# Loading the expert weights during the last attention windows: SBUF overlay order, QK slot rotation, phase barrier and the start of the FFN phase

A Trainium2 kernel in raw Bass, reviewed for correctness before it was run.

## The reference

~~~python
import numpy as np
import jax
import jax.numpy as jnp
def _softmax(x, axis=-1):
    return jax.nn.softmax(x, axis=axis)
def _gelu(x):
    return jax.nn.gelu(x, approximate=True)
def _silu(x):
    return jax.nn.silu(x)
def _sigmoid(x):
    return jax.nn.sigmoid(x)
def _layernorm(x, axis=-1, eps=1e-05):
    m = jnp.mean(x, axis=axis, keepdims=True)
    v = jnp.var(x, axis=axis, keepdims=True)
    return (x - m) / jnp.sqrt(v + eps)
def _scatter_add(tgt, idx, src, axis=0):
    return tgt.at[idx].add(src)
def _segment_sum(src, seg, n):
    return jax.ops.segment_sum(src, seg, n)
kernel_name = 'mk_adaln_d1_jaxref_r4_bd6188'
def setup_inputs(seed: int=0):
    np.random.seed(seed)
    _w = jnp.asarray
    def _L0_attn_setup():
        import jax, jax.numpy as jnp
        import numpy as np
        D_MODEL = 256
        N_HEADS = 16
        SEQ_LEN = 512
        BATCH = 4
        D_HEAD = D_MODEL // N_HEADS
        key = jax.random.key(seed)
        ks = jax.random.split(key, 5)
        s = 1.0 / np.sqrt(D_MODEL)
        x = jax.random.normal(ks[0], (BATCH, SEQ_LEN, D_MODEL), dtype=jnp.float32)
        W_qkv = jax.random.uniform(ks[1], (3 * D_MODEL, D_MODEL), jnp.float32, -s, s)
        b_qkv = jax.random.uniform(ks[2], (3 * D_MODEL,), jnp.float32, -s, s)
        W_o = jax.random.uniform(ks[3], (D_MODEL, D_MODEL), jnp.float32, -s, s)
        b_o = jax.random.uniform(ks[4], (D_MODEL,), jnp.float32, -s, s)
        return {'x': x, 'W_qkv': W_qkv, 'b_qkv': b_qkv, 'W_o': W_o, 'b_o': b_o}
    _L0_attn_in = _L0_attn_setup()
    def _L0_ffn_setup():
        import jax, jax.numpy as jnp
        import numpy as np
        D_MODEL, D_FF, N_EXPERTS, TOP_K = (256, 512, 8, 2)
        B, S = (2, 512)
        key = jax.random.key(seed)
        k1, k2, k3, k4 = jax.random.split(key, 4)
        scale = 0.02
        return {'x': jax.random.normal(k1, (B, S, D_MODEL), dtype=jnp.float32), 'gate_w': jax.random.normal(k2, (D_MODEL, N_EXPERTS), dtype=jnp.float32) * scale, 'w1': jax.random.normal(k3, (N_EXPERTS, D_MODEL, D_FF), dtype=jnp.float32) * scale, 'w2': jax.random.normal(k4, (N_EXPERTS, D_FF, D_MODEL), dtype=jnp.float32) * scale}
    _L0_ffn_in = _L0_ffn_setup()
    _L0_c = _w((lambda *s: np.random.randn(*s).astype(np.float32) * 0.05)(4, 256))
    _L0_wmod = _w((lambda *s: np.random.randn(*s).astype(np.float32) * 0.05)(256, 6 * 256) * 256 ** (-0.5))
    _d = {'L0_attn_x': _L0_attn_in['x'], 'L0_attn_W_qkv': _L0_attn_in['W_qkv'], 'L0_attn_b_qkv': _L0_attn_in['b_qkv'], 'L0_attn_W_o': _L0_attn_in['W_o'], 'L0_attn_b_o': _L0_attn_in['b_o'], 'L0_ffn_gate_w': _L0_ffn_in['gate_w'], 'L0_ffn_w1': _L0_ffn_in['w1'], 'L0_ffn_w2': _L0_ffn_in['w2'], 'L0_c': _L0_c, 'L0_wmod': _L0_wmod}
    _x0 = _d['L0_attn_x']
    _d['L0_attn_x'] = jax.random.normal(jax.random.fold_in(jax.random.key(seed), 1), (4, 1024, 256), dtype=_x0.dtype)
    del _x0
    return _d
def reference(L0_attn_x, L0_attn_W_qkv, L0_attn_b_qkv, L0_attn_W_o, L0_attn_b_o, L0_ffn_gate_w, L0_ffn_w1, L0_ffn_w2, L0_c, L0_wmod):
    def _L0_attn_ref(x, W_qkv, b_qkv, W_o, b_o):
        import jax, jax.numpy as jnp
        import numpy as np
        D_MODEL = 256
        N_HEADS = 16
        SEQ_LEN = 512
        BATCH = 4
        D_HEAD = D_MODEL // N_HEADS
        b, t, d = x.shape
        qkv = x @ W_qkv.T + b_qkv
        qkv = qkv.reshape(b, t, 3, N_HEADS, D_HEAD)
        Q, K, V = jnp.moveaxis(qkv, 2, 0)
        Q = Q.transpose(0, 2, 1, 3)
        K = K.transpose(0, 2, 1, 3)
        V = V.transpose(0, 2, 1, 3)
        scores = jnp.einsum('bhqd,bhkd->bhqk', Q, K) / np.sqrt(D_HEAD)
        causal = jnp.triu(jnp.full((t, t), -jnp.inf, dtype=scores.dtype), k=1)
        attn = jax.nn.softmax(scores + causal, axis=-1)
        O = jnp.einsum('bhqk,bhkd->bhqd', attn, V)
        O = O.transpose(0, 2, 1, 3).reshape(b, t, d)
        return O @ W_o.T + b_o
    def _L0_ffn_ref(x, gate_w, w1, w2):
        import jax, jax.numpy as jnp
        import numpy as np
        D_MODEL, D_FF, N_EXPERTS, TOP_K = (256, 512, 8, 2)
        B, S = (2, 512)
        router_logits = jnp.einsum('bsd,de->bse', x, gate_w)
        top_logits, top_idx = jax.lax.top_k(router_logits, TOP_K)
        top_w = jax.nn.softmax(top_logits, axis=-1)
        combine = jnp.sum(jax.nn.one_hot(top_idx, N_EXPERTS, dtype=x.dtype) * top_w[..., None], axis=-2)
        h = jax.nn.silu(jnp.einsum('bsd,edf->ebsf', x, w1))
        y = jnp.einsum('ebsf,efd->ebsd', h, w2)
        out = jnp.einsum('ebsd,bse->bsd', y, combine)
        return out
    x = L0_attn_x
    mod = (_silu(L0_c) @ L0_wmod).reshape(L0_c.shape[0], 6, 1, -1)
    sa, ca, ga, sb, cb, gb = (mod[:, 0], mod[:, 1], mod[:, 2], mod[:, 3], mod[:, 4], mod[:, 5])
    ga = (2 * (ga >= 0) - 1) * jnp.maximum(jnp.abs(ga), 0.25)
    gb = (2 * (gb >= 0) - 1) * jnp.maximum(jnp.abs(gb), 0.25)
    h = _layernorm(x, axis=-1) * (1 + ca) + sa
    x = x + ga * _L0_attn_ref(h, L0_attn_W_qkv, L0_attn_b_qkv, L0_attn_W_o, L0_attn_b_o)
    h = _layernorm(x, axis=-1) * (1 + cb) + sb
    x = x + gb * _L0_ffn_ref(h, L0_ffn_gate_w, L0_ffn_w1, L0_ffn_w2)
    return x
_drawn_inputs = setup_inputs
def setup_inputs(seed=0):
    import zlib
    import numpy as np
    out = dict(_drawn_inputs(seed))
    spreads = {}
    factors = {'L0_attn_W_qkv': 7.467,
     'L0_attn_b_qkv': 8.0,
     'L0_attn_W_o': 5.903,
     'L0_attn_b_o': 21.513,
     'L0_ffn_gate_w': 4.912,
     'L0_ffn_w1': 4.274,
     'L0_ffn_w2': 4.233,
     'L0_c': 3.062,
     'L0_wmod': 3.011}
    for name, (base, spread) in spreads.items():
        noise = np.random.default_rng([zlib.crc32(name.encode()), seed]).standard_normal(out[name].shape)
        drawn = base * np.exp(spread * noise) if base else spread * noise
        out[name] = jnp.asarray(drawn.astype(out[name].dtype))
    for name, factor in factors.items():
        out[name] = (out[name] * factor).astype(out[name].dtype)
    return out
~~~

## The kernel before

This version passed the check below.

Parts that the change does not touch are left out, as marked.

~~~python
from contextlib import ExitStack
import concourse.bass as bass
from concourse import mybir
F32 = mybir.dt.float32
FR = mybir.dt.float32r
BF16 = mybir.dt.bfloat16
I32 = mybir.dt.int32
U32 = mybir.dt.uint32
ACT = mybir.ActivationFunctionType
ALU = mybir.AluOpType
AX = mybir.AxisListType
B, T, D, H = 4, 1024, 256, 16
NT = T // 128
E, FF = 8, 512
NG = 4 * B
NEG = -1.0e30
EPS = 1e-5
NW = 24
SEGS = ((0, 3), (3, 4))
NTILES = tuple(((b1 - b0) * T * 2 + E * 127) // 128 for b0, b1 in SEGS)
class Sem:
    def __init__(self, handle, step=1):
        self.h, self.n, self.step = handle, 0, step
class Queues:
    def __init__(self):
        self.q = {e: [] for e in ("sync", "gpsimd", "scalar", "vector", "tensor")}
    def put(self, eng, fn, waits=(), sig=None):
        if sig is not None:
            sig.n += sig.step
        self.q[eng].append((tuple(w for w in waits if w is not None), fn, sig))
        return None if sig is None else (sig, sig.n)
    def play(self, name, eng):
        seen = {}
        for waits, fn, sig in self.q[name]:
            for s, v in waits:
                if v > seen.get(s, 0):
                    eng.wait_ge(s.h, v)
                    seen[s] = v
            if fn is None:
# ... lines 40 to 43 left out
def adaln_block(nc, x, wqkvT, b_qk, b_v, woT, b_o, gate_w, w1, w2, cT, wmod, iota, out):
    ctx = ExitStack()
    Q = Queues()
    def sem(name, step=1):
        return Sem(ctx.enter_context(nc.semaphore(name)), step)
    def sb(name, shape, dt=F32, c=None):
        return (c or ctx).enter_context(nc.sbuf_tensor(name, shape, dt))
    def ps(name, shape, c=None):
        return (c or ctx).enter_context(nc.psum_tensor(name, shape, F32))
    with ctx:
        ident = sb("ident", [128, 128])
        X = sb("X", [128, B * NT, D])
        GB = sb("GB", [128, B, D])
        MOD = sb("MOD", [128, 8, B])
        SBB = sb("SBB", [128, B, D])
        CBB = sb("CBB", [128, B, D])
        LG = sb("LG", [128, B * NT, E])
        V8 = sb("V8", [128, B * NT, 8])
        I8 = sb("I8", [128, B * NT, 8], U32)
        IF = sb("IF", [128, B * NT, 2])
        TW = sb("TW", [128, 2, B * NT])
        OH = sb("OH", [128, 2, B * NT, E], BF16)
        OM = sb("OM", [128, B * NT, E], BF16)
        CC = sb("CC", [128, 25, E])
        TI = sb("TI", [128, E], I32)
        TC = sb("TC", [128, E + 1])
        TF = sb("TF", [128, E])
        DS = sb("DS", [128, 2, B * NT], U32)
        TQ = sb("TQ", [1, 64])
        TE = sb("TE", [1, len(SEGS), 64], I32)
        IO = sb("IO", [128, 64])
        LOW = sb("LOW", [128, 128], BF16)
        ONE = sb("ONE", [128, 128], BF16)
        hT = sb("hT", [128, 2, T])
        XN = sb("XN", [128, 4, D])
        H2 = XN[:, 0:2, :].rearrange("p a (k n) -> p (a k) n", k=2)
        BNS = sb("BNS", [128, 2, 6])
        MV = sb("MV", [128, B * NT, 2])
        RS = sb("RS", [128, B * NT])
        RT = sb("RT", [128, B * NT])
        VE = sb("VE", [128, B * NT])
        GW = sb("GW", [128, 2, E])
        att = ExitStack()
        identb = sb("identb", [128, 128], BF16, att)
        MT = sb("MT", [128, 128], BF16, att)
        MK = sb("MK", [128, 512], BF16, att)
        W = sb("W", [128, 2, 768], F32, att)
        WO = sb("WO", [128, 2, D], F32, att)
        GA = sb("GA", [128, B, D], F32, att)
        BQ = sb("BQ", [128, 4], F32, att)
        BV = sb("BV", [128, D], F32, att)
        BO = sb("BO", [128, D], F32, att)
        CS = sb("CS", [128, 2, B], F32, att)
        CB = XN[:, 0, :].rearrange("p (k n) -> p k n", k=2)
        V = sb("V", [128, 2, NT, H, 17], F32, att)
        SF = sb("SF", [128, 2, 512], F32, att)
        SP = sb("SP", [128, 3, 2, T], BF16, att)
        QK = sb("QK", [128, 3, 4, 2, T], BF16, att)
        PR = sb("PR", [128, 5, 2, 512], F32, att)
        OS = sb("OS", [128, 2, T], F32, att)
        OP = sb("OP", [128, 2, T], F32, att)
        LP = sb("LP", [128, T], F32, att)
        JK = sb("JK", [128, 2, 512], BF16, att)
        MXA = sb("MXA", [128, 2, 4, 8], F32, att)
        MXF = sb("MXF", [128, 2, 4, 4], F32, att)
        CR = sb("CR", [128, 4, 8], F32, att)
        CP = sb("CP", [128, 3, 4, 8], BF16, att)
        CT = sb("CT", [96, 2, 128], BF16, att)
        LC = sb("LC", [128, 64], F32, att)
        TM = sb("TM", [128, 2, D], F32, att)
        GBO = TM[:, 0, :]
        WM = PR[:, 0:3, :, :].rearrange("p a b n -> p (a b n)").rearrange("p (k n) -> p k n", k=2)
        att.close()
        ffn = ExitStack()
        W1 = sb("W1", [128, E, 2, FF], F32, ffn)
        W2 = sb("W2", [128, E, 4, D], F32, ffn)
        XL = sb("XL", [128, 4, D], F32, ffn)
        XT = sb("XT", [128, 2, 2, 128], F32, ffn)
        HS = sb("HS", [128, 2, FF], F32, ffn)
        HT = sb("HT", [128, 2, 4, 128], F32, ffn)
        YO = sb("YO", [128, 4, D], F32, ffn)
        YG = sb("YG", [128, 3, 2, D], F32, ffn)
        XR = sb("XR", [128, 3, D], F32, ffn)
        AC = sb("AC", [128, 3, D], F32, ffn)
        ffn.close()
        PX = ps("PX", [128, 512])
        pat = ExitStack()
        PS = [ps(f"PS{i}", [128, 512], pat) for i in range(3)]
        PM = [ps(f"PM{i}", [128, 512], pat) for i in range(3)]
        PO = ps("PO", [128, 512], pat)
        pat.close()
        pff = ExitStack()
        PXT = ps("PXT", [128, 4, 128], pff)
        PH = [ps(f"PH{i}", [128, 512], pff) for i in range(2)]
        PHT = [ps(f"PHT{i}", [128, 4, 128], pff) for i in range(2)]
        PY = [ps(f"PY{i}", [128, 512], pff) for i in range(2)]
        pff.close()
        CD = nc.dram_tensor("CD", [NG, 96, 128], BF16).ap()
        SD = nc.dram_tensor("SD", [2 * B, 3, 2, 128, T], BF16).ap()
        LD = nc.dram_tensor("LD", [2 * B, 8, T], F32).ap()
        X2 = nc.dram_tensor("X2", [B, T, D], F32).ap()
        XS = [nc.dram_tensor(f"XS{i}", [128 * n, D], F32).ap() for i, n in enumerate(NTILES)]
        YS = [nc.dram_tensor(f"YS{i}", [128 * n, D], F32).ap() for i, n in enumerate(NTILES)]
        LR = nc.dram_tensor("LR", [2 * B, 8, T], F32).ap()
# ... lines 148 to 175 left out
        s_pool = sem("s_pool")
        def act(fn, waits=()):
            return Q.put("scalar", fn, waits, s_act)
        def dve(fn, waits=()):
            return Q.put("vector", fn, waits, s_dve)
        def pool(fn, waits=()):
            return Q.put("gpsimd", fn, (*waits, (s_pool, s_pool.n)), s_pool)
        def pe(fn, waits=(), sig=None):
            return Q.put("tensor", fn, waits, sig)
        def dma(out_, in_, waits, sig):
            return Q.put("sync", lambda e: e.dma_start(out_, in_), waits, sig)
        t_xl = [dma(X[:, 0:NT, :], x[0].rearrange("(t p) d -> p t d", p=128), (), s_x[0])]
        dma(CS[:, :, :], cT.rearrange("(k p) b -> p k b", p=128), (), s_ld[0])
# ... lines 189 to 194 left out
        for b in range(1, B):
            t_xl.append(dma(X[:, b * NT:(b + 1) * NT, :], x[b].rearrange("(t p) d -> p t d", p=128), (), s_x[b]))
        t_gw = dma(GW[:, :, :], gate_w.rearrange("(k p) n -> p k n", p=128), (), s_ld[2])
        def select(m, op, fill, base, step, mult, w):
            return pool(lambda e: e.affine_select(out=m, in_=m, compare_op=op, fill=fill, base=base,
                                                  pattern=[[step, 128]], channel_multiplier=mult), (w,))
        t = pool(lambda e: e.memset(ident[:, :], 0.0))
        t_id = select(ident[:, :], ALU.not_equal, 1.0, 0, -1, 1, t)
        t = pool(lambda e: e.memset(identb[:, :], 0.0))
        select(identb[:, :], ALU.not_equal, 1.0, 0, -1, 1, t)
        t = pool(lambda e: e.memset(MT[:, :], 0.0))
        select(MT[:, :], ALU.is_ge, NEG, 0, 1, -1, t)
        t = pool(lambda e: e.memset(MK[:, :], 0.0))
        t_const = select(MK[:, 384:512], ALU.is_ge, NEG, 0, -1, 1, t)
        pool(lambda e: e.memset(V[:, :, :, :, 16:17], 1.0))
        for r in range(3):
            t_pad = pool(lambda e, r=r: e.memset(QK[96:128, r, :, 1, :], -1.0))
        t = pool(lambda e: e.memset(ONE[:, :], 1.0))
        t = pool(lambda e: e.memset(LOW[:, :], 1.0), (t,))
        t_low = select(LOW[:, :], ALU.is_ge, 0.0, -1, 1, -1, t)
        t_io = dma(IO[:, :], iota.partition_broadcast(128), (), s_ld[3])
        t = pool(lambda e: e.memset(TM[:, :, :], 0.0))
        for i, n in enumerate(NTILES):
            t_zero = dma(XS[i].rearrange("(a p) n -> p a n", p=128),
                         TM[:, 0:1, :].broadcast_to([128, n, D]), (t,), s_z)
        t_cs = act(lambda e: e.activation(CS[:, :, :], CS[:, :, :], ACT.Silu), (t_c0,))
        px_free = [None]
        for i, col in enumerate((0, 128, 256, 384, 768, 896, 1024, 1152)):
            for k in range(2):
                t = pe(lambda e, i=i, k=k, col=col: e.matmul(
# ... lines 225 to 232 left out
        bns_t = [None, None]
        def norm_tile_stats(n, waits):
            k = n % 2
            t = dve(lambda e: e.bn_stats(BNS[:, k, :], X[:, n, :]), (*waits, bns_t[k]))
            bns_t[k] = dve(lambda e: e.bn_aggr(MV[:, n, :], BNS[:, k, :]), (t,))
            return bns_t[k]
        def norm_rstd(n0, n1, t):
# ... lines 240 to 250 left out
            return t
        def norm_tile(b, n, waits):
            return dve(lambda e: e.tensor_scalar(XN[:, n % 4, :], X[:, b * NT + n, :],
                                                 MV[:, b * NT + n, 0:1], RS[:, b * NT + n:b * NT + n + 1],
                                                 ALU.subtract, ALU.mult), waits)
        st = {"xn_free": None, "hT_free": None}
        def turn(b, k, half, t_xn, px, px_busy, shift, gain):
# ... lines 258 to 297 left out
        def items_norm(b):
            def tiles(half):
                def go():
                    for n in range(4 * half, 4 * half + 4):
# ... lines 302 to 309 left out
        def item_stats(b0, b1):
            def go():
                for n in range(b0 * NT, b1 * NT):
                    t = norm_tile_stats(n, (t_xl[n // NT],))
                    if b0 > 0 and n % 4 == 3:
                        yield 1
                st["stats"] = norm_rstd(b0 * NT, b1 * NT, t)
            return go
        def item_v(b, tp):
            def go():
                for j in range(2):
                    n = 2 * tp + j
                    for k in range(2):
                        t = pe(lambda e, n=n, j=j, k=k: e.matmul(
                            PX[:, j * 256:(j + 1) * 256], hT[:, k, n * 128:(n + 1) * 128], W[:, k, 512:768],
                            start=(k == 0), stop=(k == 1)), (t_hT[b], last_px[0], t_w),
                            s_px if (j, k) == (1, 1) else None)
                st["hT_v"] = t
                last_px[0] = dve(lambda e: e.tensor_tensor(
                    V[:, b % 2, 2 * tp:2 * tp + 2, :, 0:16],
                    PX[:, :].rearrange("p (t h d) -> p t h d", t=2, h=H),
                    BV[:, :].rearrange("p (h d) -> p h d", h=H).unsqueeze(1).broadcast_to([128, 2, H, 16]),
                    ALU.add), (t, v_free.get(b - 2)))
                t_v[b] = last_px[0]
            return go
        def item_qk(u, which, half):
            b, c = divmod(u, 2)
            def go():
                for k in range(2):
                    t = pe(lambda e, k=k: e.matmul(
                        PX[:, :], W[:, k, which * 256 + c * 128:which * 256 + (c + 1) * 128],
                        hT[:, k, half * 512:(half + 1) * 512], start=(k == 0), stop=(k == 1)),
                        (t_hT[b], last_px[0], t_w), s_px if k == 1 else None)
                st["hT_free"] = t
                sl = slice(half * 512, (half + 1) * 512)
# ... lines 345 to 347 left out
                free = t_spd.get(u - 1)
                q = SF[:, f, :]
                last_px[0] = t = act(lambda e: e.activation(q, PX[:, :], ACT.Identity, bias=bias), (t, sf_free[f]))
                for n in range(2):
                    yield 1
                    part = SP[:, n, which, sl]
                    rest = q if n == 0 else SP[:, 2, which, sl]
                    t = dve(lambda e, part=part: e.tensor_copy(part, q), (t, free))
                    t = pool(lambda e, part=part, rest=rest: e.tensor_tensor(rest, q, part, ALU.subtract), (t,))
                sf_free[f] = t
                if (which, half) == (1, 1):
                    t_spd[u] = Q.put("gpsimd", lambda e: e.dma_start(
                        SD[u].rearrange("a w p t -> p (a w) t"), SP[:, :, :, :].rearrange("p a w t -> p (a w) t")),
                        (t,), s_sp)
            return go
        def replicate(g):
            r, u, gi = g % 3, g // 2, g % 4
            free = t_stfree.get(g - 3)
            t0 = pool(lambda e: e.memset(QK[96:128, r, :, 0, :], 0.0), (free,))
            r0 = 64 * (gi % 2)
            for n in range(6):
                for which, part in ((0, (0, 0, 0, 1, 1, 2)[n]), (1, (0, 1, 2, 0, 1, 0)[n])):
                    t_rep[g] = dma(QK[16 * n:16 * n + 16, r, :, which, :],
                                   SD[u, part, which, r0:r0 + 64, :].rearrange("(h r) t -> r h t", r=16),
                                   (t_spd[u], free), s_rep[r])
            t_pads[g] = (t0, t_pad)
        pm_n, pm_free = [0], [None] * 3
        jk_n, jk_t = [0], [None] * 2
        def m_steps(g):
            r, mb = g % 3, g % 2
            steps = []
            for h in range(4):
                for qt in range(8):
                    if qt >= 4:
                        steps.append((h, qt, 0, 4, False))
                        steps.append((h, qt, 4, qt + 1, True))
                    else:
                        steps.append((h, qt, 0, qt + 1, True))
            def mk(h, qt, k0, k1, diag, last):
                n = 128 * (k1 - k0)
                def go():
                    m = pm_n[0] % 3
                    pm_n[0] += 1
                    t = pe(lambda e: e.matmul(PM[m][:, 0:n], QK[:, r, h, 0, qt * 128:(qt + 1) * 128],
                                              QK[:, r, h, 1, k0 * 128:k1 * 128], start=True, stop=True),
                           (t_rep[g], *t_pads[g], pm_free[m]), s_m)
                    if diag:
                        jk = jk_n[0] % 2
                        jk_n[0] += 1
                        jk_t[jk] = pm_free[m] = dve(lambda e: e.tensor_tensor_reduce(
                            JK[:, jk, 0:n], PM[m][:, 0:n], MK[:, 512 - n:512], 1.0, -3.0e38, ALU.add, ALU.max,
                            MXA[:, mb, h, qt:qt + 1]), (t, t_const, t_c.get(g - 2), jk_t[jk]))
                    else:
                        pm_free[m] = dve(lambda e: e.tensor_reduce(MXF[:, mb, h, qt - 4:qt - 3], PM[m][:, 0:n],
                                                                   AX.X, ALU.max), (t,))
                    if last:
                        st["m_last", g] = (t, pm_free[m])
                return go
            return [mk(*s, last=(n == len(steps) - 1)) for n, s in enumerate(steps)]
        def item_c(g):
            r, mb = g % 3, g % 2
            def go():
                t_mm, t_mx = st["m_last", g]
                t = dve(lambda e: e.tensor_tensor(MXA[:, mb, :, 4:8], MXA[:, mb, :, 4:8], MXF[:, mb, :, :],
                                                  ALU.max), (t_mx,))
                src = MXA[:, mb, :, :]
                for n in range(3):
                    t = dve(lambda e, n=n, src=src: e.tensor_copy(CP[:, n, :, :], src), (t, st.get("cp_free")))
                    if n < 2:
                        t = dve(lambda e, n=n, src=src: e.tensor_tensor(CR[:, :, :], src, CP[:, n, :, :],
                                                                        ALU.subtract), (t,))
                        src = CR[:, :, :]
                yield 2
                pxb = PX[:, :].bitcast(BF16)[0:96, 0:128]
                t = st["cp_free"] = pe(lambda e: e.transpose(
                    pxb, CP[:, :, :, :].rearrange("p s h q -> p (s h q)"), identb[:, :]),
                    (t, last_px[0], t_const), s_px)
                last_px[0] = dve(lambda e: e.tensor_copy(CT[:, mb, :], pxb), (t, t_c.get(g - 2)))
                t = dma(CD[g], CT[:, mb, :], (last_px[0],), s_c1)
                t_c[g] = dma(QK[96:99, r, :, 0, :], CD[g].rearrange("(s h q) n -> s h (q n)", s=3, h=4),
                             (t, t_mm), s_c2)
            return go
        n_st = [0]
        ps_free = [None] * 3
        pr_free = [None] * 5
        po_free = [t_po]
        def st_steps(g):
            b, gi, r = g // 4, g % 4, g % 3
            steps, pvs = [], {}
            for f in range(2):
                for j in range(4 * f + 4):
                    for pair in range(2):
                        steps.append((f, j, pair))
            exps = {}
            def score(f, j, pair):
                def go(i):
                    k, slot = n_st[0] % 3, n_st[0] // 2 % 5
                    n_st[0] += 1
                    c0 = 128 * max(0, j - 4 * f)
                    diag = j >= 4 * f
                    h = 2 * pair + i
# ... lines 449 to 452 left out
                    if diag:
                        t = pe(lambda e: e.matmul(
                            PS[k][:, c0:c0 + 128], identb[:, :], MT[:, :], start=False, stop=True,
                            skip_group_check=True), (t_const,), s_st)
                    t_stfree[g] = t
                    ps_free[k] = act(lambda e: e.activation(PR[:, slot, i, c0:512], PS[k][:, c0:512], ACT.Exp,
                                                            scale=0.25), (t, pr_free[slot], st["wm_free"]))
                    exps[f, j, h] = (ps_free[k], slot, c0)
                return go
            def pv(f, j):
                def go():
                    last = j == 4 * f + 3
                    for i in range(4):
                        te, slot, c0 = exps[f, j, i]
                        t = pe(lambda e, i=i, slot=slot, c0=c0: e.matmul(
                            PO[32 * i:32 * i + 17, c0:512], V[:, b % 2, j, 4 * gi + i, :],
                            PR[:, slot, i % 2, c0:512], start=(j == 0), stop=last, skip_group_check=True),
                            (te, t_v[b], po_free[0] if j == 0 else None), s_pv if i == 3 else None)
                    for pr in range(2):
                        pr_free[exps[f, j, 2 * pr][1]] = t
                    v_free[b] = t
                    if last:
                        po_free[0] = act(lambda e: e.activation(OS[:, g % 2, 512 * f:512 * f + 512], PO[:, :],
                                                                ACT.Copy), (t, t_ost.get(g - 2), st["gates"]))
                        st["os", g] = po_free[0]
                return go
            for n, (f, j, pair) in enumerate(steps):
                if pair == 1:
                    pvs[n + 2] = pv(f, j)
            return [score(*s) for s in steps], pvs
        def item_od(g):
            b, gi = g // 4, g % 4
            c = gi // 2
            def go():
                w8 = (st["os", g], op_free[0], st.get(("op", 2 * b + c - 2)))
                for i in range(4):
                    row = 16 * ((4 * gi + i) % 8)
                    dma(OP[row:row + 16, c, :], OS[32 * i:32 * i + 16, g % 2, :], w8, s_od[g % 2])
                h0 = 4 * (gi % 2)
                t_ost[g] = dma(LD[g // 2, h0:h0 + 4, :], OS[16:128:32, g % 2, :], w8, s_od[g % 2])
            return go
        def item_recip(u):
            def go():
                t = dma(LC[:, :], LD[u].rearrange("h (a n) -> (h a) n", a=16), (t_ost[2 * u + 1],), s_l1)
                yield 11
                t = dve(lambda e: e.reciprocal(LC[:, :], LC[:, :]), (t,))
                t = dma(LR[u].rearrange("h (a n) -> (h a) n", a=16), LC[:, :], (t,), s_l1)
                for h in range(8):
                    st["lp"] = dma(LP[16 * h:16 * h + 16, :], LR[u, h, :].partition_broadcast(16),
                                   (t, st.get("lp_free")), s_l2)
            return go
        def item_div(u):
            c = u % 2
            def go():
                st["lp_free"] = st["op"] = st["op", u] = pool(
                    lambda e: e.tensor_tensor(OP[:, c, :], OP[:, c, :], LP[:, :], ALU.mult), (st["lp"],))
            return go
        st["tm"] = t_zero
        def item_out(b, tp):
            def go():
                for j in range(2):
# ... lines 514 to 520 left out
                last_px[0] = t = dve(lambda e: e.tensor_tensor(
                    TM[:, :, :], PX[:, :].rearrange("p (t d) -> p t d", t=2),
                    GA[:, b:b + 1, :].broadcast_to([128, 2, D]), ALU.mult), (t, st["tm"], st["xb", min(b + 1, B - 1)]))
                xs = X[:, b * NT + 2 * tp:b * NT + 2 * tp + 2, :]
                st["tm"] = pool(lambda e: e.tensor_tensor(xs, xs, TM[:, :, :], ALU.add), (t, st["xb", b]))
            return go
        def item_bias(b):
            def go():
                t = pool(lambda e: e.tensor_tensor(GBO, GA[:, b, :], BO[:, :], ALU.mult),
                         (st["gates"], t_w, st["tm"], st.get(("xb", b - 1))))
                xs = X[:, b * NT:(b + 1) * NT, :]
                st["xb", b] = pool(lambda e: e.tensor_tensor(
                    xs, xs, GBO.unsqueeze(1).broadcast_to([128, NT, D]), ALU.add), (t, st["xn"]))
            return go
        t_lg, t_h2, t_route, t_sc = {}, {}, {}, {}
        def item_ln2(b):
            n0 = b * NT
            def go():
                t_x2 = (st["tm"], st["xb", b])
                for n in range(n0, n0 + NT):
                    t = norm_tile_stats(n, t_x2)
                    if n % 4 == 3:
                        yield 1
                ts = norm_rstd(n0, n0 + NT, t)
                t_d = dma(X2[b].rearrange("(t p) d -> p t d", p=128), X[:, n0:n0 + NT, :], t_x2, s_x2[b])
                yield 3
                for tp in range(4):
                    for n in range(n0 + 2 * tp, n0 + 2 * tp + 2):
                        t = dve(lambda e, n=n: e.tensor_scalar(X[:, n, :], X[:, n, :], MV[:, n, 0:1], RS[:, n:n + 1],
                                                               ALU.subtract, ALU.mult), (ts, t_d))
                    xs = X[:, n0 + 2 * tp:n0 + 2 * tp + 2, :]
                    t = pool(lambda e, xs=xs: e.tensor_tensor(
                        xs, xs, CBB[:, b:b + 1, :].broadcast_to([128, 2, D]), ALU.mult), (t, st["cbb"]))
                    t_h2[b, tp] = pool(lambda e, xs=xs: e.tensor_tensor(
                        xs, xs, SBB[:, b:b + 1, :].broadcast_to([128, 2, D]), ALU.add), (t,))
                    yield 1
            return go
        def item_logits(b, tp):
            n0 = b * NT + 2 * tp
            def go():
                for i in range(4):
# ... lines 562 to 574 left out
            return go
        def item_route(s):
            b0, b1 = SEGS[s]
            n0, nt = b0 * NT, (b1 - b0) * NT
# ... lines 579 to 634 left out
            return go
        def item_scatter(s, n):
            def go():
                b = n // NT
                for k in range(2):
                    t_sc[s] = Q.put("gpsimd", lambda e, k=k: e.indirect_dma_start(
                        XS[s], bass.IndirectOffsetOnAxis(ap=DS[:, k, n:n + 1], axis=0), X[:, n, :], None,
                        bounds_check=128 * NTILES[s] - 1, oob_is_err=True),
                        (t_route[s], t_zero, t_h2[b, n % NT // 2]), s_sc[s])
            return go
        maxes = {}
        pending = {}
        now = [0]
        def run(f):
            r = f() if callable(f) else f
            if r is not None:
                n = next(r, None)
                if n is not None:
                    pending.setdefault(now[0] + n, []).append(r)
        for w in range(-3, NG + 1):
            at = {k: [] for k in range(NW + 3)}
            fill = {k: ([], []) for k in range(NW + 3)}
            def place(k, f):
                at[k].append(f)
            g2 = w + 2
            if 0 <= g2 < NG:
                replicate(g2)
            if w >= 1:
                if w % 4 == 1 and w > 4:
                    place(14, item_od(w - 1))
                else:
                    item_od(w - 1)()
                if w % 2 == 0:
                    place(0, item_recip(w // 2 - 1))
                    place(18, item_div(w // 2 - 1))
            if w >= 5 and w % 4 == 1 or w == NG:
                b = (w - 1) // 4 - 1 + (w == NG)
                for tp, k in enumerate((7, 8, 10, 12) if w < NG else (19, 20, 21, 22)):
                    place(k, item_out(b, tp))
            if w >= 5 and w % 4 == 1 and w // 4 - 1 < B - 1:
                place(16, item_ln2(w // 4 - 1))
            if w >= 5 and w % 4 == 2 and w // 4 - 1 < B - 1:
                for tp in range(4):
                    place(9 + 2 * tp, item_logits(w // 4 - 1, tp))
            if w == 14:
                place(20, item_route(0))
            if w == 15:
                for n in range(3 * NT):
                    place(n, item_scatter(0, n))
            if w == -3:
                place(0, item_stats(0, 1))
            if w == -2:
                place(0, item_gates)
                place(10, item_stats(1, B))
            if (w + 3) % 4 == 0 and (w + 3) // 4 < B:
                for k, f in zip((0, 1, 2, 4, 5, 6), items_norm((w + 3) // 4)):
                    place(k, f)
            if (w + 2) % 4 == 0 and (w + 2) // 4 < B:
                place(12, item_bias((w + 2) // 4))
                for tp in range(4):
                    place(2 + 2 * tp, item_v((w + 2) // 4, tp))
# ... lines 696 to 710 left out
            for k in range(NW + 2):
# ... lines 712 to 717 left out
                for f in fill[k][1]:
                    f()
                for f in pending.pop(now[0], []) + at[k]:
                    run(f)
                if k in pvs:
                    pvs[k]()
                if k < NW - 1 or w == NG:
                    now[0] += 1
        t_attn = st["tm"]
        t_allpe = [(s_st, s_st.n), (s_m, s_m.n), (s_pv, s_pv.n), (s_px, s_px.n)]
        t_alleng = [(s_act, s_act.n), (s_dve, s_dve.n), (s_pool, s_pool.n)]
        t_alldma = [(s, s.n) for s in s_rep] + [(s_c1, s_c1.n), (s_c2, s_c2.n), (s_od[0], s_od[0].n), (s_od[1], s_od[1].n), (s_sp, s_sp.n), (s_l1, s_l1.n),
                                                      (s_l2, s_l2.n)]
        bar = t_allpe + t_alleng + t_alldma
        for eng in ("sync", "gpsimd", "scalar", "vector", "tensor"):
            Q.put(eng, None, bar)
        for h in range(2):
            es = slice(4 * h, 4 * h + 4)
            dma(W1[:, es, :, :], w1[es].rearrange("e (k p) f -> p e k f", p=128), (), s_w1)
            t_w1 = dma(W2[:, es, :, :], w2[es].rearrange("e (k p) d -> p e k d", p=128), (), s_w1)
        tiles = [(s, i) for s in range(len(SEGS)) for i in range(NTILES[s])]
        NF = len(tiles)
        xl_free, xt_free, hs_free, ht_free = [None] * 4, [None] * 2, [None] * 2, [None] * 2
        pxt_free, ph_free, pht_free, py_free, yo_free = [None] * 2, [None] * 2, [None] * 2, [None] * 2, [None] * 4
        loads = []
        t_yall = {}
        t_xload, t_xt, t_hs, t_ht = {}, {}, {}, {}
        def f_load(t):
            s, i = tiles[t]
            t_xload[t] = dma(XL[:, t % 4, :], XS[s][128 * i:128 * i + 128, :], (t_sc[s], xl_free[t % 4]), s_xl[t % 4])
        def f_turn_x(t):
            k = t % 2
            for c in range(2):
                w = pe(lambda e, c=c: e.transpose(PXT[:, c, :], XL[:, t % 4, c * 128:(c + 1) * 128], ident[:, :]),
                       (t_xload[t], pxt_free[0]), s_fx if c == 1 else None)
            xl_free[t % 4] = w
            t_xt[t] = pxt_free[0] = act(lambda e: e.activation(XT[:, k, :, :], PXT[:, 0:2, :], ACT.Copy),
                                        (w, xt_free[k]))
        def expert(e, t):
            s, i = tiles[t]
            return e.value_load(TE[0:1, s, i:i + 1], min_val=0, max_val=E - 1)
        def f_up(t):
            k = t % 2
            waits = (t_xt[t], t_w1, ph_free[k], st["te", tiles[t][0]])
            def go(e):
                v = expert(e, t)
                for c in range(2):
                    ins = e.matmul(PH[k][:, :], XT[:, k, c, :],
                                   W1[:, bass.ds(v, 1), c, :].rearrange("p a n -> p (a n)"),
                                   start=(c == 0), stop=(c == 1))
                return ins
            xt_free[k] = w = pe(go, waits, s_fh)
            t_hs[t] = ph_free[k] = act(lambda e: e.activation(HS[:, k, :], PH[k][:, :], ACT.Silu), (w, hs_free[k]))
        def f_turn_h(t):
            k = t % 2
            for c in range(4):
                w = pe(lambda e, c=c: e.transpose(PHT[k][:, c, :], HS[:, k, c * 128:(c + 1) * 128], ident[:, :]),
                       (t_hs[t], pht_free[k]), s_ft if c == 3 else None)
            hs_free[k] = w
            t_ht[t] = pht_free[k] = dve(lambda e: e.tensor_copy(HT[:, k, :, :], PHT[k][:, :, :]), (w, ht_free[k]))
# ... lines 778 to 793 left out
        def item_gather(s, n):
            def go():
# ... lines 796 to 811 left out
                xr_free[r] = t = dve(lambda e: e.tensor_tensor(AC[:, r, :], AC[:, r, :], XR[:, r, :], ALU.add),
                                     (t, t_x))
                ac_free[r] = dma(out[b, rows, :], AC[:, r, :], (t,), s_out[r])
            return go
        at = {}
        def place_f(k, f):
            at.setdefault(k, []).append(f)
        place_f(0, item_ln2(B - 1))
        for tp in range(4):
            place_f(8 + 2 * tp, item_logits(B - 1, tp))
        place_f(18, item_route(1))
        for n in range(NT):
            place_f(24 + n, item_scatter(1, 3 * NT + n))
        n_a = NTILES[0] + 3
        for n in range(3 * NT):
            place_f(n_a + n, item_gather(0, n))
        for n in range(NT):
            place_f(NF + 3 + n, item_gather(1, 3 * NT + n))
        pending.clear()
        now[0] = 0
        for t in range(3):
            f_load(t)
        f_turn_x(0)
        for t in range(NF + 4 + NT):
            if t + 3 < NF:
                loads.append(t + 3)
            while loads and tiles[loads[0]][0] in t_sc:
                f_load(loads.pop(0))
            if t < NF:
# ... lines 841 to 855 left out
        @block.sync
        def _(eng):
            Q.play("sync", eng)
        @block.gpsimd
        def _(eng):
            Q.play("gpsimd", eng)
        @block.scalar
        def _(eng):
            Q.play("scalar", eng)
        @block.vector
        def _(eng):
            Q.play("vector", eng)
        @block.tensor
        def _(eng):
            Q.play("tensor", eng)
def kernel(**inputs):
# ... lines 872 to 891 left out
    for name, a in src.items():
        a = np.ascontiguousarray(a)
        arrays[f"in_{name}"] = a
        args.append(nc.dram_tensor(f"in_{name}", a.shape, mb.dt.from_np(a.dtype), kind="ExternalInput").ap())
    args.append(nc.dram_tensor("out_0", (4, 1024, 256), mb.dt.float32, kind="ExternalOutput").ap())
# ... lines 897 to 900 left out
~~~

## The change

The attention-phase buffers are reordered so that those which die first lie under the FFN weights. W1 can then be loaded during window `NG - 3` and W2 during window `NG - 1`, instead of after a full barrier. V is split in two and the QK slots are renumbered with `slot_of`, so the last live slot and the last live V stay clear of the weights. The empty window `w == NG` is dropped. Its division and output projection for the last batch move into the FFN loop, and the phase barrier shrinks to the compute semaphores.

~~~diff
--- before.py
+++ after.py
@@ -73,9 +73,8 @@
         TE = sb("TE", [1, len(SEGS), 64], I32)
         IO = sb("IO", [128, 64])
         LOW = sb("LOW", [128, 128], BF16)
         ONE = sb("ONE", [128, 128], BF16)
-        hT = sb("hT", [128, 2, T])
         XN = sb("XN", [128, 4, D])
         H2 = XN[:, 0:2, :].rearrange("p a (k n) -> p (a k) n", k=2)
         BNS = sb("BNS", [128, 2, 6])
         MV = sb("MV", [128, B * NT, 2])
@@ -83,24 +82,26 @@
         RT = sb("RT", [128, B * NT])
         VE = sb("VE", [128, B * NT])
         GW = sb("GW", [128, 2, E])
         att = ExitStack()
+        hT = sb("hT", [128, 2, T], F32, att)
+        W = sb("W", [128, 2, 768], F32, att)
+        SP = sb("SP", [128, 3, 2, T], BF16, att)
+        SF = sb("SF", [128, 2, 512], F32, att)
+        V = [sb("V0", [128, NT, H, 17], F32, att)]
+        QK = sb("QK", [128, 3, 4, 2, T], BF16, att)
+        PR = sb("PR", [128, 5, 2, 512], F32, att)
+        V.append(sb("V1", [128, NT, H, 17], F32, att))
         identb = sb("identb", [128, 128], BF16, att)
         MT = sb("MT", [128, 128], BF16, att)
         MK = sb("MK", [128, 512], BF16, att)
-        W = sb("W", [128, 2, 768], F32, att)
         WO = sb("WO", [128, 2, D], F32, att)
         GA = sb("GA", [128, B, D], F32, att)
         BQ = sb("BQ", [128, 4], F32, att)
         BV = sb("BV", [128, D], F32, att)
         BO = sb("BO", [128, D], F32, att)
         CS = sb("CS", [128, 2, B], F32, att)
         CB = XN[:, 0, :].rearrange("p (k n) -> p k n", k=2)
-        V = sb("V", [128, 2, NT, H, 17], F32, att)
-        SF = sb("SF", [128, 2, 512], F32, att)
-        SP = sb("SP", [128, 3, 2, T], BF16, att)
-        QK = sb("QK", [128, 3, 4, 2, T], BF16, att)
-        PR = sb("PR", [128, 5, 2, 512], F32, att)
         OS = sb("OS", [128, 2, T], F32, att)
         OP = sb("OP", [128, 2, T], F32, att)
         LP = sb("LP", [128, T], F32, att)
         JK = sb("JK", [128, 2, 512], BF16, att)
@@ -205,9 +206,10 @@
         t = pool(lambda e: e.memset(MT[:, :], 0.0))
         select(MT[:, :], ALU.is_ge, NEG, 0, 1, -1, t)
         t = pool(lambda e: e.memset(MK[:, :], 0.0))
         t_const = select(MK[:, 384:512], ALU.is_ge, NEG, 0, -1, 1, t)
-        pool(lambda e: e.memset(V[:, :, :, :, 16:17], 1.0))
+        for v in V:
+            pool(lambda e, v=v: e.memset(v[:, :, :, 16:17], 1.0))
         for r in range(3):
             t_pad = pool(lambda e, r=r: e.memset(QK[96:128, r, :, 1, :], -1.0))
         t = pool(lambda e: e.memset(ONE[:, :], 1.0))
         t = pool(lambda e: e.memset(LOW[:, :], 1.0), (t,))
@@ -325,9 +327,9 @@
                             start=(k == 0), stop=(k == 1)), (t_hT[b], last_px[0], t_w),
                             s_px if (j, k) == (1, 1) else None)
                 st["hT_v"] = t
                 last_px[0] = dve(lambda e: e.tensor_tensor(
-                    V[:, b % 2, 2 * tp:2 * tp + 2, :, 0:16],
+                    V[b % 2][:, 2 * tp:2 * tp + 2, :, 0:16],
                     PX[:, :].rearrange("p (t h d) -> p t h d", t=2, h=H),
                     BV[:, :].rearrange("p (h d) -> p h d", h=H).unsqueeze(1).broadcast_to([128, 2, H, 16]),
                     ALU.add), (t, v_free.get(b - 2)))
                 t_v[b] = last_px[0]
@@ -359,10 +361,12 @@
                     t_spd[u] = Q.put("gpsimd", lambda e: e.dma_start(
                         SD[u].rearrange("a w p t -> p (a w) t"), SP[:, :, :, :].rearrange("p a w t -> p (a w) t")),
                         (t,), s_sp)
             return go
+        def slot_of(g):
+            return (g - (NG - 3)) % 3
         def replicate(g):
-            r, u, gi = g % 3, g // 2, g % 4
+            r, u, gi = slot_of(g), g // 2, g % 4
             free = t_stfree.get(g - 3)
             t0 = pool(lambda e: e.memset(QK[96:128, r, :, 0, :], 0.0), (free,))
             r0 = 64 * (gi % 2)
             for n in range(6):
@@ -373,9 +377,9 @@
             t_pads[g] = (t0, t_pad)
         pm_n, pm_free = [0], [None] * 3
         jk_n, jk_t = [0], [None] * 2
         def m_steps(g):
-            r, mb = g % 3, g % 2
+            r, mb = slot_of(g), g % 2
             steps = []
             for h in range(4):
                 for qt in range(8):
                     if qt >= 4:
@@ -404,9 +408,9 @@
                         st["m_last", g] = (t, pm_free[m])
                 return go
             return [mk(*s, last=(n == len(steps) - 1)) for n, s in enumerate(steps)]
         def item_c(g):
-            r, mb = g % 3, g % 2
+            r, mb = slot_of(g), g % 2
             def go():
                 t_mm, t_mx = st["m_last", g]
                 t = dve(lambda e: e.tensor_tensor(MXA[:, mb, :, 4:8], MXA[:, mb, :, 4:8], MXF[:, mb, :, :],
                                                   ALU.max), (t_mx,))
@@ -431,9 +435,9 @@
         ps_free = [None] * 3
         pr_free = [None] * 5
         po_free = [t_po]
         def st_steps(g):
-            b, gi, r = g // 4, g % 4, g % 3
+            b, gi, r = g // 4, g % 4, slot_of(g)
             steps, pvs = [], {}
             for f in range(2):
                 for j in range(4 * f + 4):
                     for pair in range(2):
@@ -464,9 +468,9 @@
                     last = j == 4 * f + 3
                     for i in range(4):
                         te, slot, c0 = exps[f, j, i]
                         t = pe(lambda e, i=i, slot=slot, c0=c0: e.matmul(
-                            PO[32 * i:32 * i + 17, c0:512], V[:, b % 2, j, 4 * gi + i, :],
+                            PO[32 * i:32 * i + 17, c0:512], V[b % 2][:, j, 4 * gi + i, :],
                             PR[:, slot, i % 2, c0:512], start=(j == 0), stop=last, skip_group_check=True),
                             (te, t_v[b], po_free[0] if j == 0 else None), s_pv if i == 3 else None)
                     for pr in range(2):
                         pr_free[exps[f, j, 2 * pr][1]] = t
@@ -490,12 +494,12 @@
                     dma(OP[row:row + 16, c, :], OS[32 * i:32 * i + 16, g % 2, :], w8, s_od[g % 2])
                 h0 = 4 * (gi % 2)
                 t_ost[g] = dma(LD[g // 2, h0:h0 + 4, :], OS[16:128:32, g % 2, :], w8, s_od[g % 2])
             return go
-        def item_recip(u):
+        def item_recip(u, wait=11):
             def go():
                 t = dma(LC[:, :], LD[u].rearrange("h (a n) -> (h a) n", a=16), (t_ost[2 * u + 1],), s_l1)
-                yield 11
+                yield wait
                 t = dve(lambda e: e.reciprocal(LC[:, :], LC[:, :]), (t,))
                 t = dma(LR[u].rearrange("h (a n) -> (h a) n", a=16), LC[:, :], (t,), s_l1)
                 for h in range(8):
                     st["lp"] = dma(LP[16 * h:16 * h + 16, :], LR[u, h, :].partition_broadcast(16),
@@ -532,9 +536,9 @@
                 st["xb", b] = pool(lambda e: e.tensor_tensor(
                     xs, xs, GBO.unsqueeze(1).broadcast_to([128, NT, D]), ALU.add), (t, st["xn"]))
             return go
         t_lg, t_h2, t_route, t_sc = {}, {}, {}, {}
-        def item_ln2(b):
+        def item_ln2(b, wait=3):
             n0 = b * NT
             def go():
                 t_x2 = (st["tm"], st["xb", b])
                 for n in range(n0, n0 + NT):
@@ -542,9 +546,9 @@
                     if n % 4 == 3:
                         yield 1
                 ts = norm_rstd(n0, n0 + NT, t)
                 t_d = dma(X2[b].rearrange("(t p) d -> p t d", p=128), X[:, n0:n0 + NT, :], t_x2, s_x2[b])
-                yield 3
+                yield wait
                 for tp in range(4):
                     for n in range(n0 + 2 * tp, n0 + 2 * tp + 2):
                         t = dve(lambda e, n=n: e.tensor_scalar(X[:, n, :], X[:, n, :], MV[:, n, 0:1], RS[:, n:n + 1],
                                                                ALU.subtract, ALU.mult), (ts, t_d))
@@ -650,9 +654,20 @@
             if r is not None:
                 n = next(r, None)
                 if n is not None:
                     pending.setdefault(now[0] + n, []).append(r)
-        for w in range(-3, NG + 1):
+        def load_weights(w):
+            bar = counts()
+            def part(dst, src, i):
+                def go():
+                    st["w1"] = dma(dst[:, 2 * i:2 * i + 2, :, :],
+                                   src[2 * i:2 * i + 2].rearrange("e (k p) f -> p e k f", p=128), bar, s_w1)
+                return go
+            for i in range(4):
+                place(2 + 3 * i, part(*((W1, w1) if w == NG - 3 else (W2, w2)), i))
+        def counts():
+            return [(x, x.n) for x in (s_st, s_m, s_pv, s_px, s_act, s_dve, s_pool)]
+        for w in range(-3, NG):
             at = {k: [] for k in range(NW + 3)}
             fill = {k: ([], []) for k in range(NW + 3)}
             def place(k, f):
                 at[k].append(f)
@@ -666,17 +681,19 @@
                     item_od(w - 1)()
                 if w % 2 == 0:
                     place(0, item_recip(w // 2 - 1))
                     place(18, item_div(w // 2 - 1))
-            if w >= 5 and w % 4 == 1 or w == NG:
-                b = (w - 1) // 4 - 1 + (w == NG)
-                for tp, k in enumerate((7, 8, 10, 12) if w < NG else (19, 20, 21, 22)):
+            if w >= 5 and w % 4 == 1:
+                b = (w - 1) // 4 - 1
+                for tp, k in enumerate((7, 8, 10, 12)):
                     place(k, item_out(b, tp))
             if w >= 5 and w % 4 == 1 and w // 4 - 1 < B - 1:
                 place(16, item_ln2(w // 4 - 1))
             if w >= 5 and w % 4 == 2 and w // 4 - 1 < B - 1:
                 for tp in range(4):
                     place(9 + 2 * tp, item_logits(w // 4 - 1, tp))
+            if w in (NG - 3, NG - 1):
+                load_weights(w)
             if w == 14:
                 place(20, item_route(0))
             if w == 15:
                 for n in range(3 * NT):
@@ -720,22 +737,14 @@
                 for f in pending.pop(now[0], []) + at[k]:
                     run(f)
                 if k in pvs:
                     pvs[k]()
-                if k < NW - 1 or w == NG:
+                if k < NW - 1 or w == NG - 1:
                     now[0] += 1
-        t_attn = st["tm"]
-        t_allpe = [(s_st, s_st.n), (s_m, s_m.n), (s_pv, s_pv.n), (s_px, s_px.n)]
-        t_alleng = [(s_act, s_act.n), (s_dve, s_dve.n), (s_pool, s_pool.n)]
-        t_alldma = [(s, s.n) for s in s_rep] + [(s_c1, s_c1.n), (s_c2, s_c2.n), (s_od[0], s_od[0].n), (s_od[1], s_od[1].n), (s_sp, s_sp.n), (s_l1, s_l1.n),
-                                                      (s_l2, s_l2.n)]
-        bar = t_allpe + t_alleng + t_alldma
-        for eng in ("sync", "gpsimd", "scalar", "vector", "tensor"):
+        bar = counts()
+        for eng in ("sync", "scalar", "vector", "tensor"):
             Q.put(eng, None, bar)
-        for h in range(2):
-            es = slice(4 * h, 4 * h + 4)
-            dma(W1[:, es, :, :], w1[es].rearrange("e (k p) f -> p e k f", p=128), (), s_w1)
-            t_w1 = dma(W2[:, es, :, :], w2[es].rearrange("e (k p) d -> p e k d", p=128), (), s_w1)
+        item_od(NG - 1)()
         tiles = [(s, i) for s in range(len(SEGS)) for i in range(NTILES[s])]
         NF = len(tiles)
         xl_free, xt_free, hs_free, ht_free = [None] * 4, [None] * 2, [None] * 2, [None] * 2
         pxt_free, ph_free, pht_free, py_free, yo_free = [None] * 2, [None] * 2, [None] * 2, [None] * 2, [None] * 4
@@ -757,9 +766,9 @@
             s, i = tiles[t]
             return e.value_load(TE[0:1, s, i:i + 1], min_val=0, max_val=E - 1)
         def f_up(t):
             k = t % 2
-            waits = (t_xt[t], t_w1, ph_free[k], st["te", tiles[t][0]])
+            waits = (t_xt[t], st["w1"], ph_free[k], st["te", tiles[t][0]])
             def go(e):
                 v = expert(e, t)
                 for c in range(2):
                     ins = e.matmul(PH[k][:, :], XT[:, k, c, :],
@@ -815,20 +824,24 @@
             return go
         at = {}
         def place_f(k, f):
             at.setdefault(k, []).append(f)
-        place_f(0, item_ln2(B - 1))
+        place_f(0, item_recip(2 * B - 1, 2))
+        place_f(4, item_div(2 * B - 1))
         for tp in range(4):
-            place_f(8 + 2 * tp, item_logits(B - 1, tp))
-        place_f(18, item_route(1))
+            place_f(6 + tp, item_out(B - 1, tp))
+        place_f(11, item_ln2(B - 1, 1))
+        for tp in range(4):
+            place_f(19 + 2 * tp, item_logits(B - 1, tp))
+        place_f(28, item_route(1))
         for n in range(NT):
-            place_f(24 + n, item_scatter(1, 3 * NT + n))
+            place_f(32 + n, item_scatter(1, 3 * NT + n))
         n_a = NTILES[0] + 3
         for n in range(3 * NT):
             place_f(n_a + n, item_gather(0, n))
         for n in range(NT):
             place_f(NF + 3 + n, item_gather(1, 3 * NT + n))
-        pending.clear()
+        assert not pending
         now[0] = 0
         for t in range(3):
             f_load(t)
         f_turn_x(0)
~~~

## The check

The check is the build for the chip, then a run in the instruction-level simulator with its race detector on. The run must end, and the outputs must be finite and agree with the reference within bounds. The ways it can end:

A. it passes
B. a data race: two accesses to the same memory (SBUF, PSUM or DRAM) that nothing orders, a PSUM bank conflict among them
C. a semaphore race: a wait that different increments can meet, or an increment or clear that is not ordered with a wait and can change what the wait sees
D. deadlock or hang: instructions wait on each other for ever, whether the build finds the cycle, the simulator stops, or the run times out
E. NaN or inf turns up in an output or on the way
F. wrong values: finite, but they differ from the reference by more than the check allows
G. a read of memory that was never written or still holds another tile's data, or an access out of bounds
H. the build refuses the kernel: no space, an operand or instruction that the hardware rules do not allow, or a check of the builder such as low-precision accumulation
I. the chip stops the program with an error

## The review, before the run

**Overlay arithmetic** (bytes per partition from the start of `att`, taking addresses to ascend).
- `hT` 0–8192, `W` to 14336, `SP` to 26624, `SF` to 30720, `V0` to 39424.
- `QK` to 88576, with slots at 39424, 55808 and 72192. `PR` to 109056, `V1` to 117760, everything else above.
- FFN side: `W1` 0–32768, `W2` to 65536, `XL` to 69632, `XT` to 71680, `HS` to 75776, `HT` to 79872, `YO` to 83968, `YG` to 90112, `XR` and `AC` to 96256.
- `V1`, `OS`, `OP`, `LP`, `LC`, `TM`, `GA`, `WO` and `identb` are never covered. Late `item_od`, `item_recip`, `item_div` and `item_out` calls are therefore safe against FFN buffers.

**W1, window 13.**
- It covers `hT`, `W`, `SP`, `SF` and 2 KiB of `V0`.
- `item_v(3)` runs in window 10. `replicate(14)` in window 12 needs `t_spd[7]`, so every `item_qk` is traced before that window.
- `V0` last serves b=2, groups 8–11. Its `pv` tail ends at k=25 of window 11.
- `counts()` at window 13 covers these PE, ACT, DVE and Pool uses.
- It omits `s_sp`, the GpSimd DMA that reads `SP`. `replicate(14)` already made the sync queue wait `t_spd[u]` with u=7, and the W1 loads follow in that queue. Closed.

**W2, window 15.**
- It covers the rest of `V0`, slot 0 and part of slot 1.
- `slot_of` gives g=13→0, 14→1, 15→2. Window 15 scores only g=15, in slot 2, which starts at 72192, above 65536.
- `s_rep` writes were consumed by `m_steps` through `t_rep[g]`. The `s_c2` rows must have landed before the scores of g=14, which `s_st` counts.
- `slot_of` replaces `g % 3` in replicate, max, correction and score. `t_stfree.get(g - 3)` still names the same slot's previous user, and `s_rep[r]` follows it.

**Semaphore `s_w1`.** Eight loads of 16 give 128, and `f_up` reads `st["w1"]` after all are traced, so it waits for the total. Per the Trainium skill (DMA: Bandwidth & Descriptors), only the full count shows that data landed. PE is in order, so later reads of W2 are covered.

**Reduced barrier.**
- Sync, ACT, DVE and PE wait on all compute counts before touching the PSUM banks shared by `pat` and `pff`, or QK/PR bytes.
- GpSimd no longer waits, but cannot access PSUM (Trainium skill, PSUM — Partial Sum Buffer). Its FFN-phase write into covered bytes is the gather into `YG`. That needs the YS stores, which the sync engine issues after its own barrier.
- The dropped DMA semaphores guard buffers outside the overlay or were consumed earlier.

**Late batch 3.**
- `item_recip(7, 2)` resumes at 2, and `item_div` is at 4.
- `item_out` runs at 6–9. `item_ln2(3, 1)` starts at 11 and sets `t_h2` at 14–17.
- Logits run at 19–25, route at 28, scatter at 32–39.
- Segment-1 loads begin at t=52 (`NTILES` = 55, 23), when `t_sc[1]` is final.
- Route already fits in three steps from window 14, k=20, to window 15, so four suffice.

**Pending work.** Window 15 places only scatters and weight loads, with no yields. `item_ln2(2)` ends in window 14. `assert not pending` should hold.

**Deadlock.** Every wait names an earlier-traced ticket, including those in `counts()`, so no cycle can form.

**Old oddity.** `item_recip` waits only `t_ost[2 * u + 1]`, not the even group's `s_od[0]`. The final division in the passing version had the same reliance, and the change adds none.

**Shapes, space, numerics.**
- `V[b % 2][:, 2 * tp:2 * tp + 2, :, 0:16]` keeps the shape, and both ones columns are set.
- The peak SBUF size is unchanged because `hT` only moves.
- Arithmetic is unchanged.

**Least trust.** The gap from the last logits (25) to the route (28) shrinks from four steps to three, and the body of `item_logits` is partly left out. One or two steps of yield fit. A left-out use of `t_attn`, `t_w1` or late `hT` would also break it, but nothing shown suggests one.

Chances: A 85, B 6, C 1, D 2, E 1, F 2, G 1, H 2, I 0.

Forecast: A

## The result

The version failed with a semaphore race.

~~~text
SemaphoreRace: The program ends on core 0 but no engine of the core is ordered after these semaphore increments. Wait for each on core 0 before the program ends (a plain Pool drain also waits for Pool's own DMAs):
  semaphore $115 s_od0: SP (I-562) (incremented it to 640)
~~~

## The repair

A later version passed the same check. Against the failing version:

~~~diff
--- before.py
+++ after.py
@@ -491,19 +491,19 @@
                 w8 = (st["os", g], op_free[0], st.get(("op", 2 * b + c - 2)))
                 for i in range(4):
                     row = 16 * ((4 * gi + i) % 8)
                     dma(OP[row:row + 16, c, :], OS[32 * i:32 * i + 16, g % 2, :], w8, s_od[g % 2])
                 h0 = 4 * (gi % 2)
                 t_ost[g] = dma(LD[g // 2, h0:h0 + 4, :], OS[16:128:32, g % 2, :], w8, s_od[g % 2])
             return go
         def item_recip(u, wait=11):
             def go():
-                t = dma(LC[:, :], LD[u].rearrange("h (a n) -> (h a) n", a=16), (t_ost[2 * u + 1],), s_l1)
+                t = dma(LC[:, :], LD[u].rearrange("h (a n) -> (h a) n", a=16), (t_ost[2 * u], t_ost[2 * u + 1]), s_l1)
                 yield wait
                 t = dve(lambda e: e.reciprocal(LC[:, :], LC[:, :]), (t,))
                 t = dma(LR[u].rearrange("h (a n) -> (h a) n", a=16), LC[:, :], (t,), s_l1)
                 for h in range(8):
                     st["lp"] = dma(LP[16 * h:16 * h + 16, :], LR[u, h, :].partition_broadcast(16),
                                    (t, st.get("lp_free")), s_l2)
             return go
         def item_div(u):
             c = u % 2
~~~

## Why

**The semaphore.** `item_od(g)` issues five DMAs on `s_od[g % 2]`: four into `OP` and one into `LD`. The last one's ticket is `t_ost[g]`. Even groups 0, 2, …, 14 are eight, so `s_od[0]` receives 8 × 5 = 40 increments. At 16 each that is 640, the value in the message. The increment to 640 is therefore group 14's store to `LD`, ticket `t_ost[14]`.

**Who waits for it.** The lines shown hold two uses of these tickets.
- The `PO` evacuation waits `t_ost.get(g - 2)`, because `OS` has two halves. For g = 14 that is `t_ost[12]`, value 7 × 80 = 560. Only a group 16 would wait for `t_ost[14]`, and `NG` is 16, so the groups end at 15.
- `item_recip(u)` waits `(t_ost[2 * u + 1],)`. For u = 7 that is `t_ost[15]`, which is on `s_od[1]`.

So `s_od[0]` is waited for up to 560, and nothing waits for 640.

**What the change removed.** Before the change, `t_alldma` held `(s_od[0], s_od[0].n)`. The barrier stood after window 16, so all five engines waited for 640. The new `bar = counts()` holds only `s_st, s_m, s_pv, s_px, s_act, s_dve, s_pool`. With the old list went the only wait for group 14's last increment, and the program could end with no engine ordered after it.

The other dropped entries that can be traced have a later wait:
- `s_od[1]` through `item_recip(7)`;
- `s_sp` through `replicate`;
- `s_rep` through the max matmuls;
- `s_c1` through the `CD` load;
- `s_l1` through the `LP` loads;
- `s_l2` through `item_div`.

The final wait on `s_c2` is not in the lines shown. The tool lists `s_od0` alone.

**The repair.** It is one line: the load of `LC` now waits `(t_ost[2 * u], t_ost[2 * u + 1])`. For u = 7 the sync engine waits for 640 on `s_od[0]`, so the increment is ordered before the end.

The load reads all eight head rows of `LD[u]`, and `t_ost[2 * u]` is the ticket of the store that writes rows 0 to 3. The wait also reaches `item_div`: it waits for the `LP` loads, which follow the `LC` load, so its read of the even group's rows of `OP` comes after those DMAs. The value is unambiguous, since the even group 2u + 2 issues its DMAs only after `item_recip(u)` has been traced.

For u below 7 the same line adds a wait that the message did not ask for. Those tickets were already waited for later, by the evacuation of group 2u + 2. The other lines of the diff are context.

**Not settled.** The earlier version passed with the u = 7 reads of `LD` and `OP` equally without a wait on the even group's DMAs, because its barrier came after them. Nothing shown tells why no data race was reported there. Restoring only the `s_od[0]` entry in the new `bar` would presumably also clear the message. The sync engine waits `bar` before the `LC` load for u = 7, so that load would be ordered too, but the `LC` loads for u below 7 would still lack the wait (not run).

## On a chip

The Trainium skill's DMA page says that two DMAs on the same queue are not ordered and that completion is not FIFO per issuing engine, but also that an engine's increment lands only after its earlier writes, so the full wait for group 15's 16-partition `OP` copies, later on the same queue, likely covers group 14's data. By the code those DMAs are issued about a window earlier, and the version before the change relied on the same order. Nothing shown says what an unawaited increment at the program's end does on a chip.

## The review in hindsight

The review saw the missing wait and dismissed it: "`item_recip` waits only `t_ost[2 * u + 1]`, not the even group's `s_od[0]`. The final division in the passing version had the same reliance, and the change adds none." For the data read that comparison holds. It was not made for the semaphore: the deleted `t_alldma` named `(s_od[0], s_od[0].n)`, and that entry was the only wait for group 14's last increment.

The step that hid this is "The dropped DMA semaphores guard buffers outside the overlay or were consumed earlier." It asked whether each semaphore guards a covered buffer, not whether its final value still has a waiter. `OP` and `LD` lie outside the overlay, so `s_od[0]` passed under the first half of the "or".

Going through the dropped list one entry at a time would have shown it. In the lines shown, `t_ost[14]` could be used only by group 16's evacuation, which does not exist, or by `item_recip(7)`, which takes the odd ticket. C was given 1.

The same skill page that the review cited for `s_w1` says that queue order does not give completion order. That made the "old oddity" worth a check even though it was inherited.

## What to carry to other kernels

When a barrier is trimmed, go through every removed semaphore and find another wait for its final value, not only for the buffers being reused. Tickets waited for by "the user two trips later" have no such waiter on the last trips. A consumer of data from several DMAs on different semaphores must be ordered after each of them, by a wait on it or on a later DMA of its queue that uses at least the same engines, or, for Pool's own DMAs, by a plain Pool drain: issue order on one queue does not by itself order completion. A weak wait that passed before may have passed only because a later barrier collected the increment.
